# A change to a kernel

A Trainium2 kernel in raw Bass. Each change is traced through the code before it is run; then its result is given, and at the end why.

## The inputs

From the reference program:

~~~python
kernel_name = 'mk_xattn_ffn_d1_seqx_r4_57e658'
~~~

The reference program's inputs, by name, type and shape:

~~~text
x: float32 [4, 512, 256]
ctx_1024: float32 [4, 1601, 256]
L0_xattn_Wq: float32 [256, 256]
L0_xattn_bq: float32 [256]
L0_xattn_Wk: float32 [256, 256]
L0_xattn_bk: float32 [256]
L0_xattn_Wv: float32 [256, 256]
L0_xattn_bv: float32 [256]
L0_xattn_Wo: float32 [256, 256]
L0_xattn_bo: float32 [256]
L0_ffn_gate_w: float32 [8, 256]
L0_ffn_w_up: float32 [8, 768, 256]
L0_ffn_w_down: float32 [8, 256, 384]
L0_ffn_sg_gate: float32 [384, 256]
L0_ffn_sg_up: float32 [384, 256]
L0_ffn_sg_down: float32 [256, 384]
~~~

## The kernel

This version passes the check below. Parts that the changes do not touch are left out, as marked.

~~~python
from contextlib import ExitStack
import concourse.bass as bass
from concourse import mybir
P = 128
F32 = mybir.dt.float32
F32R = mybir.dt.float32r
BF16 = mybir.dt.bfloat16
I32 = mybir.dt.int32
ALU = mybir.AluOpType
ACT = mybir.ActivationFunctionType
AX = mybir.AxisListType
NUM_HEADS = 16
# ... lines 13 to 15 left out
DMA = 16
def build(nc, x, ctxT, wqT, bq, wkT, bk, wvT, bv, woT, bo, gwT, wupT, wdnT, sgT, suT, sdT, out):
    B, S, D = x.shape
    H = NUM_HEADS
    DK = D // H
    HG = P // 32
    NG = H // HG
    HH = P // DK
    C = D // P
    QT = S // P
    N = B * S
    T = N // P
    E = gwT.shape[1]
    HALF = sgT.shape[1]
    M = HALF // P
    TOP_K = 2
    NT = (TOP_K * N + E * (P - 1)) // P
    NT += 1 - NT % 2
    assert M == B - 1
    NJ = TOP_K * T
    NCOL = 2
    NX = 4
    WHO = 2 * TOP_K
# ... lines 39 to 41 left out
    Q_PART = (0, 0, 1, 1, 0, 2)
    K_PART = (0, 1, 0, 1, 2, 0)
    ROWS = DK * len(Q_PART)
    PAIR_OF_ONES = 1.0 + 0x3F80 * 2.0 ** -23
    assert S == 512 and D == 256 and H == 2 * HH and ROWS == 96
    with ExitStack() as ctx:
        def sb(name, shape, dt=F32):
            return ctx.enter_context(nc.sbuf_tensor(name, shape, dt))
# ... lines 50 to 55 stand in the diff
        pv_bank = Bk[:, 3, :]
        xs_all = sb("x_res", [P, T, D])
# ... lines 58 to 63 stand in the diff
        gw = sb("gate_w", [P, C, 32])
        ident = sb("ident", [P, P])
        identb = sb("identb", [P, P], BF16)
        maskb = sb("maskb", [P, P], BF16)
# ... lines 68 to 80 left out
        KB = 256
        REGION = 140 * KB
        with nc.sbuf_tensor("attention", [P, REGION], F32) as attention:
            pass
        MOE = 39 * KB
# ... lines 86 to 104 stand in the diff
            lo = used[0]
            used[0] += words
            assert used[0] <= size[0], used[0] / KB
            return region[0][:, lo:lo + words]
        def parts_of(tensor, words):
            region[0], size[0], used[0] = tensor, words, 0
# ... lines 111 to 141 left out
        xn2 = part(T * D).rearrange("p (t d) -> p t d", t=T)
        xn2T = part(C * N).rearrange("p (c n) -> p c n", c=C)
        sg = part(M * S).rearrange("p (m n) -> p m n", m=M)
        lgT = sg[:, 0, :]
        TE = T * E
        parts_of(moe, MOE)
        part(2 * 2 * M * P)
# ... lines 149 to 154 stand in the diff
            return part(TE).rearrange("p (t e) -> p t e", e=E)
        lg, io, io8, oh1, oh2, ra, rb, rslot = (te() for _ in range(8))
        selb = part(TE // 2).bitcast(BF16).rearrange("p (t e) -> p t e", e=E)
        m1, m2, i1, i2, dl, ex, sm = (part(T) for _ in range(7))
        k128 = part(E * T).rearrange("p (e k) -> p e k", e=E)
        upto = part(E * E).rearrange("p (a b) -> p a b", a=E)
        tot, tiles_of, ends, base = (part(E) for _ in range(4))
# ... lines 162 to 167 left out
        own_lo = part(NJ).rearrange("p (k t) -> p k t", k=TOP_K)
        who = part(T * WHO).rearrange("p (t i) -> p t i", t=T)
        io_slot = part(P // 2).bitcast(BF16)
        io_tile = part(NT)
# ... lines 172 to 186 stand in the diff
        mean_done = sem("mean_done")
        val_ready, part1_ready, rem_ready, part2_ready, parts_ready = (sem(n) for n in
            ("val_ready", "part1_ready", "rem_ready", "part2_ready", "parts_ready"))
        rows_in = [sem(f"rows_in{g}") for g in range(NG)]
        mpart_step, mparts_ready, max_in = (sem(n) for n in
            ("mpart_step", "mparts_ready", "max_in"))
        bo_added = sem("bo_added")
        pv_full, pv_free = sem("pv_full"), sem("pv_free")
        a_full, a_free, b_full, b_free = sem("a_full"), sem("a_free"), sem("b_full"), sem("b_free")
        p_masked, rc_ready, pool_turns = sem("p_masked"), sem("rc_ready"), sem("pool_turns")
        lt_full, lt_read, lg_read, logits_full, route, d_ready, ex_ready, sel_ready = (sem(n) for n in
            ("lt_full", "lt_read", "lg_read", "logits_full", "route", "d_ready", "ex_ready", "sel_ready"))
        rank_full, rank_read = sem("rank_full"), sem("rank_read")
        rconsts, experts_known = sem("rconsts"), sem("experts_known")
        hot_built, hot_full, lists_ready = sem("hot_built"), sem("hot_full"), sem("lists_ready")
        s_up, s_sg, s_h, s_y, s_yfree = (sem(n) for n in ("s_up", "s_sg", "s_h", "s_y", "s_yfree"))
        e_in = [sem(f"e_in{i}") for i in range(NX)]
        added = [sem("added0"), sem("added1")]
        dn_hi, dn_lo, e_hThi = sem("dn_hi"), sem("dn_lo"), sem("e_hThi")
        hot_read, ld_dn = sem("hot_read"), sem("ld_dn")
# ... lines 207 to 213 stand in the diff
        def heads_in_pair(k):
            return max(2, min(HG, 1024 // ((k + 1) * P)) & ~1)
        def heads_in_bank(k):
            return 1 if k < 2 else min(HG, 512 // (S - k * P))
# ... lines 218 to 225 left out
        SLOT = [("R", 0), ("PV", 0), ("R", 1), ("PV", 1), ("R", 2),
# ... lines 227 to 236 left out
        NA = len(A_TILES)
# ... lines 238 to 241 left out
        B_LAST = B_ATT + B * B_PER - B_SLOT - 1 - NA
        B_LN2 = [B_LAST, B_LAST + C, B_LAST + 2 * C + NA, B_LAST + 3 * C + NA]
        assert B == 4
        assert A_PER % 2 == 0 and B_PER % 3 == 0 and B_SLOT % 3 == 0
        def bank(par):
            return Bk[:, (par - B) % 3, :]
# ... lines 248 to 257 stand in the diff
        @block.sync
        def _(sp):
            x_t = x.rearrange("b (k p) d -> b p k d", p=P)
            def load_x(b):
                sp.dma_start(xs_all[:, b * QT:(b + 1) * QT, :], x_t[b]).then_inc(ld_x[b], DMA)
            def load_ctx(b, done):
                sp.dma_start(cT[:, :, b * S:(b + 1) * S],
                             ctxT[b].rearrange("(c p) n -> p c n", p=P)[:, :, 0:S]).then_inc(done, DMA)
            load_x(0)
            sp.dma_start(wk, wkT.rearrange("(c p) n -> p c n", p=P)).then_inc(ld_k, DMA)
            load_ctx(0, ld_k)
            sp.dma_start(wq, wqT.rearrange("(c p) n -> p c n", p=P)).then_inc(ld_q, DMA)
            sp.dma_start(bqc, bq).then_inc(ld_q, DMA)
# ... lines 271 to 275 left out
            def stack_part(g, u, a, part):
                half, mine = g // 2, slice(g % 2 * 64, g % 2 * 64 + 64)
                heads = slice(g % 2 * HG, g % 2 * HG + HG)
                dst, order = ((qstack, Q_PART), (kstack, K_PART))[a]
# ... lines 280 to 295 left out
            sp.dma_start(wo, woT.rearrange("(c p) n -> p c n", p=P)).then_inc(ld_o, DMA)
            sp.dma_start(bo_bc, bo.partition_broadcast(P)).then_inc(ld_o, DMA)
            stack(2, 1)
            stack(3, 1)
# ... lines 300 to 305 stand in the diff
                if not final:
                    stack(0, 2 * b + 2)
                if not final:
                    sp.wait_ge(b_full, n_b + B_SLOT)
                    stack(1, 2 * b + 2)
                if final:
                    sp.wait_ge(max_in, DMA * NG * B)
                    sp.wait_ge(pads, 6)
                    for w, w_dram in ((wsg[:], sgT), (wsu[:], suT), (wsd[:], sdT), (gw[:, :, 0:E], gwT)):
                        sp.dma_start(w, w_dram.rearrange("(c p) n -> p c n", p=P)).then_inc(ld_moe, DMA)
                    for rows in acc:
                        sp.dma_start(rows[0:N].rearrange("(t p) d -> p t d", p=P),
                                     zeros[:, 0:D].rearrange("p (o d) -> p o d", o=1).to_broadcast([P, T, D])
                                     ).then_inc(acc_zeroed, DMA)
                else:
                    stack(2, 2 * b + 3)
                    sp.wait_ge(b_full, n_b + 3 * B_SLOT)
# ... lines 323 to 328 stand in the diff
                batch(b, False)
            batch(B - 1, True)
            def rows_of(dram, b):
                return dram[b * S:(b + 1) * S, 0:D].rearrange("(k p) d -> p k d", p=P)
            for b in range(B - 1):
                sp.wait_ge(xs_ready, B + b + 1)
                sp.dma_start(rows_of(xn_d, b), xn2[:, b * QT:(b + 1) * QT, :]).then_inc(xn_stored, DMA)
            sp.wait_ge(a_free, A_ALL)
# ... lines 337 to 345 stand in the diff
                for b in range(B):
                    sp.dma_start(y_sum[i][:, b * QT:(b + 1) * QT, :], rows_of(acc[i], b)).then_inc(y_in[i][b], DMA)
            sp.wait_ge(stored, DMA * 2 * B)
        @block.gpsimd
        def _(pool):
# ... lines 351 to 353 left out
            g.affine_select(out=ident[:], in_=ident[:], compare_op=ALU.not_equal, fill=1.0, base=0,
                            pattern=[[-1, P]], channel_multiplier=1).then_inc(consts, 1)
# ... lines 356 to 376 left out
            def add_bo(b):
                rows = xs_all[:, bass.ds(b * QT, QT), :]
# ... lines 379 to 419 left out
            g.iota(io, [[0, T], [1, E]], base=0, channel_multiplier=0,
                   allow_small_or_imprecise_dtypes=True).then_inc(rconsts, 1)
            g.iota(io8, [[0, T], [1, E]], base=E, channel_multiplier=0,
# ... lines 423 to 432 stand in the diff
                g.iota(dst, pattern, base=base, channel_multiplier=per_partition,
                       allow_small_or_imprecise_dtypes=True).then_inc(rconsts, 1)
            count(io_slot, [[1, P]], 0, 0)
            count(io_tile, [[1, NT]], 0, 0)
# ... lines 437 to 442 stand in the diff
            pool.wait_ge(who_stored, DMA)
            pool.wait_ge(lists_ready, 1)
            def rows_in_tile(t):
                g.indirect_dma_start(e_x[:, t % NX, :], None, xn_d,
                                     bass.IndirectOffsetOnAxis(token_of[:, t:t + 1], 0)).then_inc(e_in[t % NX], DMA)
            def add_rows(t):
                i = SUM_OF[t]
                if SUMS[i][t]:
                    pool.wait_ge(added[i], DMA * SUMS[i][t])
                pool_turn(e_yr, t + 2)
                g.indirect_dma_start(acc[i], bass.IndirectOffsetOnAxis(token_of[:, t:t + 1], 0),
                                     e_y[:, t % 2, :], None, compute_op=ALU.add).then_inc(added[i], DMA)
# ... lines 455 to 465 left out
        def _(pe):
            mm, tr = nc.tensor.matmul, nc.tensor.transpose
# ... lines 468 to 476 left out
            def rowmax_scores(g, j, n, par):
# ... lines 478 to 481 left out
                for i in range(heads):
                    h = g % 2 * HG + h0 + i
                    dst = pair(A, par)[:, i // in_bank, i % in_bank * w:(i % in_bank + 1) * w]
# ... lines 485 to 525 left out
            def project(par, a, half, b):
                w, src = ((wq, xnT), (wk, cT))[a]
# ... lines 528 to 558 left out
            def slot(g, count, n_b, par_b, rows=None, projection=None, wait_rows=None, order=SLOT):
                at = 0
                if projection:
                    projection(*rows)
                    at = 1
                if wait_rows:
                    pe.wait_ge(*wait_rows)
                for kind, j in order:
                    if kind == "R" and rows:
                        rowmax_scores((g + 1) % NG, j, rows[0] + at + j, rows[1] + at + j)
                    elif kind == "PV":
                        probs_v((g - 1) % NG, count - 1, j)
                    elif kind == "S":
                        if j == 0 and order is FIRST:
                            pe.wait_ge(b_free, B_GRP0)
                        if j == 0:
                            pe.wait_ge(max_in, DMA * (count + 1))
                        skip = 1 if rows and j >= MAX_AT else 0
                        scoresT(g, j, n_b + j + skip, par_b + j + skip)
                    elif kind == "MAX" and rows:
                        maxima(n_b + MAX_AT, par_b + MAX_AT, count + 2)
# ... lines 580 to 591 left out
            def logits(b):
# ... lines 593 to 595 left out
                dst = pv_bank[:, b * P:(b + 1) * P] if b < B - 1 else A[:, 3, 0:P]
# ... lines 597 to 604 left out
            def batch(b, final):
                n_a, par_a = A_PRO + b * A_PER, A_PRO
                n_b, par_b = B_ATT + b * B_PER, B_ATT
                count = b * NG
# ... lines 609 to 614 left out
                for g in range(1, NG):
# ... lines 616 to 618 left out
                    rows = None if final and g == 3 else (n_a, par_a)
# ... lines 620 to 673 left out
            gu = [(A[:, 0, :], A[:, 1, :]), (A[:, 2, :], A[:, 3, :])]
            def shared_up(b, lo=0, hi=M):
                for m in range(lo, hi):
                    n = b * M + m
                    if n > 1:
                        pe.wait_ge(s_h, n - 1)
                    for w, dst in zip((wsg, wsu), gu[n % 2]):
                        for c in range(C):
# ... lines 682 to 696 stand in the diff
            shared_up(0, 0, 1)
            pe.wait_ge(lt_read, 1)
# ... lines 699 to 712 left out
            for t in range(T):
                last = mm(Bk[:, 3, 0:E], onesb[:], selb[:, t, :], start=t == 0, stop=t == T - 1)
            last.then_inc(rank_full, 1)
# ... lines 716 to 729 stand in the diff
                    pe.wait_ge(e_xTr, t)
                for c in range(C):
                    last = tr(Bk[:, 0, c * P:(c + 1) * P], e_x[:, x, c * P:(c + 1) * P], ident[:])
# ... lines 733 to 735 left out
            def up(t, a, e):
                pe.wait_ge(e_xTr, t + 1)
                for i in range(2):
                    for c in range(C):
                        cols = bass.ds(e * (2 * HALF) + i * HALF, HALF)
                        dst = A[:, 2 * a + i, 0:HALF]
# ... lines 742 to 752 left out
            def down(t, a, e):
# ... lines 754 to 756 left out
                dst = Bk[:, 2, 0:D]
                for m in range(M):
                    mm(dst, e_hT_hi[:, a, m, :], wdn_hi[:, m, cols], start=m == 0, stop=False)
                    mm(dst, e_hT_hi[:, a, m, :], wdn_lo[:, m, cols], start=False, stop=False)
# ... lines 761 to 779 stand in the diff
                e_down = expert(t - 3)
                if more:
                    rows_t(t + 1, 1 - a, x, filled)
                hidden_t(t - 2, a)
                e_up = expert(t)
                down(t - 3, 1 - a, e_down)
                up(t, a, e_up)
            pe.wait_ge(dn_lo, 2 * M)
            LOOPS = (NT - 4) // NX
# ... lines 789 to 795 left out
            down(NT - 3, (NT - 3) % 2, e_last[0])
            hidden_t(NT - 1, (NT - 1) % 2)
# ... lines 798 to 805 stand in the diff
            copy = lambda o, i: nc.scalar.activation(o, i, ACT.Copy)
            def deviations(i, lo, hi):
                act.wait_ge(ln_step, 5 * (i + 1))
                nc.scalar.activation(std[:, lo:hi], st_a[:, lo:hi], ACT.Sqrt).then_inc(std_ready, 1)
            deviations(0, 0, QT)
            def part1(u, n, moved=None):
                if moved is not None:
                    groups, count = moved
                    for g in groups:
                        act.wait_ge(rows_in[g], DMA * 12 * count)
                for a in range(2):
                    act.wait_ge(*((val_ready, u + 1), (a_free, n + 1))[a])
                    copy(parts[:, a, 0, :], val[:, a, :]).then_inc(part1_ready, 1)
# ... lines 819 to 825 left out
            def stack_part(g, a, part):
                mine, heads = slice(g * 64, g * 64 + 64), slice(g * HG, g * HG + HG)
                dst, order = ((qstack, Q_PART), (kstack, K_PART))[a]
# ... lines 829 to 855 left out
            max_rows(MAX_0, B + 2, 0)
            part2(1)
# ... lines 858 to 865 stand in the diff
                    if rows is not None and j == MAX_AT:
                        max_rows(n, par, rows)
                        n, par = n + 1, par + 1
                    act.wait_ge(b_full, n + 1)
                    nc.scalar.activation(pT[k][:, h:h + heads, :], bank(par)[:, 0:heads * (S - k * P)],
                                         ACT.Exp).then_inc(b_free, 1)
                    n, par = n + 1, par + 1
                    if split is not None and (k, h + heads) == (1, HG):
# ... lines 874 to 879 stand in the diff
                    n = B_LN2[b] + c
                    act.wait_ge(b_full, n + 1)
                    copy(xn2T[:, c, b * S:(b + 1) * S], bank(n)).then_inc(b_free, 1)
            def p_v(g, count):
                act.wait_ge(pv_full, count + 1)
                copy(oT[:, g, :], pv_bank).then_inc(pv_free, 1)
            def batch(b, final):
                n, par = B_ATT + b * B_PER, B_ATT
                n_a = A_PRO + b * A_PER
                count = b * NG
                for g in range(1, NG):
                    u = None
                    if g != 2 and not final:
                        u, job = (2 * b + 2, n_a) if g == 1 else (2 * b + 3, n_a + 2 * A_GRP + 1)
# ... lines 894 to 900 stand in the diff
                    ln2_copies(0)
                    ln2_copies(1)
# ... lines 903 to 905 left out
                for tiles in A_TILES:
                    act.wait_ge(b_full, n + 1)
# ... lines 908 to 915 left out
            def logits_copy(i, cols, src):
                act.wait_ge(lt_full, i + 1)
                copy(lgT[:, cols], src).then_inc(lt_read, 1)
            ln2_copies(2)
            logits_copy(0, slice(0, S - P), pv_bank[:, 0:S - P])
            deviations(3, T - QT, T)
            act.wait_ge(xs_ready, 2 * B)
            nc.scalar.dma_start(xn_d[(B - 1) * S:N, 0:D].rearrange("(k p) d -> p k d", p=P),
                                xn2[:, (B - 1) * QT:T, :]).then_inc(xn_stored, DMA)
            ln2_copies(3)
            logits_copy(1, slice(S - P, S), A[:, 3, 0:P])
            act.wait_ge(d_ready, 1)
            nc.scalar.activation(ex, dl, ACT.Exp).then_inc(ex_ready, 1)
# ... lines 929 to 951 stand in the diff
                     ).then_inc(e_xhi, 1)
            def silu(t, a):
                act.wait_ge(e_up, t + 1)
                nc.scalar.activation(e_sg[:, a, :], A[:, 2 * a, 0:HALF], ACT.Silu).then_inc(e_sgr, 1)
            def hidden_t(t, a):
# ... lines 957 to 963 stand in the diff
            silu(1, 1)
            rows_t(3, 1)
            hidden_t(0, 0)
            silu(2, 0)
            def slot(t, a):
# ... lines 969 to 984 stand in the diff
                    act.wait_ge(y_added, B + c + 1)
                else:
                    act.wait_ge(s_yfree, B + c % 2 + 1)
                two = slice(2 * c, 2 * c + 2)
                nc.scalar.dma_start(o_t[:, two, :], xs_all[:, two, :]).then_inc(stored, DMA)
        @block.vector
        def _(dve):
# ... lines 992 to 1059 left out
            def rowmax(j, n, par):
                k, h, heads = R_JOBS[j]
                dve.wait_ge(a_full, n + 1)
                if k:
                    src = pair(A, par)[:, :, 0:heads // 2 * (k + 1) * P].rearrange("p a (h n) -> p a h n",
                                                                                 h=heads // 2)
                    dst = mneg[:, k, h:h + heads].rearrange("p (a h) -> p a h", a=2)
                else:
                    src = pair(A, par)[:, 0, :].rearrange("p (h n) -> p h n", h=HG)
                    dst = mneg[:, k, :]
                v.tensor_reduce(dst, src, AX.X, ALU.max, negate=True).then_inc(a_free, 1)
            def max_parts(n, g_count):
# ... lines 1072 to 1075 left out
                v.tensor_tensor(mrem, mneg, mparts[:, :, 0, :], ALU.subtract).then_inc(mpart_step, 1)
# ... lines 1077 to 1079 left out
                v.tensor_tensor(mparts[:, :, 2, :], mrem, mparts[:, :, 1, :], ALU.subtract).then_inc(mparts_ready, 1)
            for g in range(2):
                for j in range(A_GRP):
# ... lines 1083 to 1088 stand in the diff
                                ALU.subtract).then_inc(dn_lo, 1)
            def batch(b, final):
                n, par = A_PRO + b * A_PER, A_PRO
                for g in range(1, NG + 1):
# ... lines 1093 to 1095 left out
                    for j in range(A_GRP):
                        if splits and j == 0:
                            values(n, g // 2, par)
                            n, par = n + 1, par + 1
# ... lines 1100 to 1105 stand in the diff
                    moments(2, 0, T - QT, 2 * T - QT)
                    normalised(0, ln2_row(0)).then_inc(xs_ready, 1)
                    normalised(1, ln2_row(1)).then_inc(xs_ready, 1)
# ... lines 1109 to 1126 left out
                rows = xs_all[:, bass.ds(b * QT, QT), :]
# ... lines 1128 to 1148 left out
            dve.wait_ge(rconsts, 11)
            v.tensor_copy(lg, A[:, 2, :].rearrange("p (t w) -> p t w", w=32)[:, :, 0:E]).then_inc(lg_read, 1)
            dve.wait_ge(lg_read, 1)
# ... lines 1152 to 1158 stand in the diff
                v.tensor_tensor(rows, Bk[:, 2:4, :].rearrange("p a (k d) -> p (a k) d", k=2), rows,
                                ALU.add).then_inc(s_yfree, 1)
            link(v.tensor_reduce(m1, lg, AX.X, ALU.max))
# ... lines 1162 to 1209 left out
            v.tensor_scalar(own_lo, slot_lo, -1.0, io_p, ALU.mult, ALU.add)
            def per_row(col):
                return col.rearrange("p k (t o) -> p (k t) o", o=1).to_broadcast([P, NJ, NT])
            link(v.tensor_tensor(in_tile, per_row(slot_hi),
# ... lines 1214 to 1219 stand in the diff
                for j in js:
# ... lines 1221 to 1249 stand in the diff
                                e_xT_hi[:, a], ALU.subtract).then_inc(e_xTr, 1)
            def weights(t, x, first=False):
                if not first:
                    dve.wait_ge(e_wr, t - 1)
                both = e_w[:, x % 2, :]
                v.scalar_tensor_tensor(out=both, in0=e_x[:, x, D + TOP_K:D + WHO], scalar=expert_f[:, bass.ds(t, 1)],
                                       in1=e_x[:, x, D:D + TOP_K], op0=ALU.is_equal, op1=ALU.mult).then_inc(e_w2, 1)
                dve.wait_ge(e_w2, t + 1)
                v.tensor_reduce(weight_of[:, bass.ds(t, 1)], both, AX.X, ALU.add).then_inc(e_wr, 1)
            def hidden(t, a):
                dve.wait_ge(e_sgr, t + 1)
                v.tensor_tensor(e_h[:, a, :], A[:, 2 * a + 1, 0:HALF], e_sg[:, a, :], ALU.mult).then_inc(e_hr, 1)
            def hidden_lo(t, a):
                dve.wait_ge(e_hThi, t + 1)
                v.tensor_tensor(e_hT_lo[:, a], Bk[:, 1, 0:M * P].rearrange("p (c n) -> p c n", c=M),
                                e_hT_hi[:, a], ALU.subtract).then_inc(e_hTr, 1)
            def result(t, a, free=None):
                if free is not None:
                    dve.wait_ge(*free)
                dve.wait_ge(e_yf, t + 1)
                v.tensor_scalar(e_y[:, a, :], Bk[:, 2, 0:D], weight_of[:, bass.ds(t, 1)], None,
                                ALU.mult).then_inc(e_yr, 1)
# ... lines 1272 to 1286 stand in the diff
            hidden(1, 1)
            rows_lo(3, 1)
# ... lines 1289 to 1291 left out
            def slot(t, a, x, free):
                rows_lo(t + 1, 1 - a)
                weights(t + 1, x)
# ... lines 1295 to 1307 stand in the diff
            hidden(NT - 1, (NT - 1) % 2)
            hidden_lo(NT - 2, (NT - 2) % 2)
            result(NT - 3, (NT - 3) % 2, freed(NT - 3))
            hidden_lo(NT - 1, (NT - 1) % 2)
            result(NT - 2, (NT - 2) % 2, freed(NT - 2))
            result(NT - 1, (NT - 1) % 2, freed(NT - 1))
            def add_sum(i, at, ready):
# ... lines 1315 to 1323 stand in the diff
            dve.wait_ge(s_y, B)
            for i in range(2):
                dve.wait_ge(y_added, B + 2 * (B - 1) + i + 1)
                rows = xs_all[:, (B - 1) * QT + 2 * i:(B - 1) * QT + 2 * i + 2, :]
                v.tensor_tensor(rows, Bk[:, 2 + i, :].rearrange("p (k d) -> p k d", k=2), rows,
                                ALU.add).then_inc(s_yfree, 1)
# ... lines 1330 to 1360 left out
~~~

## The check

Each version is built for the chip and then run in the instruction-level simulator with its race detector on. The run must end, and the outputs must be finite and agree with the reference within bounds. A version can fail by a data race, a semaphore race, a deadlock, NaN or inf, wrong values, a read of memory that it has not written, or a refusal by the build. The simulator fills memory that was never written with NaN and refuses most reads of bytes that still belong to an earlier tile. The race detector takes semaphore waits and drains, with what follows from them, as order. Queue order serves between TensorE's matmuls and transposes, except in the row-tile case below; on another engine it does not order a compute instruction's write after an earlier compute instruction's read, whatever the distance. It also counts as data races, when nothing orders them, two engines on one PSUM bank and 32-partition quadrant, reads included; two matmuls from different row tiles of one tiling mode into one bank and quadrant; and two Pool instructions in which different Q7 cores both read or both write the same 16 partitions, the cores being counted from each operand's start partition. A wait on an engine's compute instruction covers its earlier compute instructions. Most reads of SBUF or PSUM bytes last written under another tensor's name are refused, padding included.

## Change 1, to the kernel above

~~~diff
--- before.py
+++ after.py
@@ -50,6 +50,7 @@
         def sem(name):
             return ctx.enter_context(nc.semaphore(name))
         xn_d = nc.dram_tensor("normed_rows", (N + P, D + WHO), F32, kind="Internal").ap()
+        up_lo_d = nc.dram_tensor("up_low_parts", (P, C, E * 2 * HALF), F32, kind="Internal").ap()
         acc = [nc.dram_tensor(f"sum_rows{i}", (N + P, D), F32, kind="Internal").ap() for i in range(2)]
         A = ctx.enter_context(nc.psum_tensor("set_a", [P, 4, 512], F32))
         Bk = ctx.enter_context(nc.psum_tensor("set_b", [P, 4, 512], F32))
@@ -58,6 +59,8 @@
         with nc.sbuf_tensor("w_down", [P, M, E * D], F32) as wdn:
             pass
         wdn_lo = sb("w_down_lo", [P, M, E * D], F32R)
+        with nc.sbuf_tensor("w_sg_lo", [P, C, HALF], F32R) as wsg_lo, nc.sbuf_tensor("w_su_lo", [P, C, HALF], F32R) as wsu_lo:
+            pass
         wsg = sb("w_sg", [P, C, HALF])
         wsu = sb("w_su", [P, C, HALF])
         wsd = sb("w_sd", [P, M, D])
@@ -86,19 +89,22 @@
         with nc.sbuf_tensor("e_hT_hi", [P, 2, M, P], F32R) as e_hT_hi, \
                 nc.sbuf_tensor("e_hT_lo", [P, 2, M, P], F32R) as e_hT_lo:
             pass
+        with nc.sbuf_tensor("moe_parts", [P, MOE], F32R) as moe_r:
+            pass
         moe = sb("moe", [P, MOE])
+        ROUTER = 2068
+        with nc.sbuf_tensor("router", [P, ROUTER], F32) as router:
+            pass
         e_xT_hi = sb("e_xT_hi", [P, 2, C, P], F32R)
         e_xT_lo = sb("e_xT_lo", [P, 2, C, P], F32R)
         e_x = sb("e_x", [P, NX, D + WHO])
         e_w = sb("e_w", [P, 2, TOP_K])
-        with nc.sbuf_tensor("ahead_of_router", [P, 24 * KB], F32) as ahead:
-            with nc.sbuf_tensor("router", [P, 24 * KB], F32) as router:
-                pass
-        ROUTER = 24 * KB
-        wup_hi = sb("wup_hi", [P, C, E * 2 * HALF], F32R)
         with nc.sbuf_tensor("wup", [P, C, E * 2 * HALF], F32) as wup:
             pass
+        wup_hi = sb("wup_hi", [P, C, E * 2 * HALF], F32R)
         wup_lo = sb("wup_lo", [P, C, E * 2 * HALF], F32R)
+        with nc.sbuf_tensor("up_ahead", [P, M, E * D], F32) as ahead:
+            pass
         wdn_hi = sb("w_down_hi", [P, M, E * D], F32R)
         region, size, used = [attention], [REGION], [0]
         def part(words):
@@ -149,6 +155,11 @@
         e_sg = part(2 * HALF).rearrange("p (a d) -> p a d", a=2)
         e_h = part(2 * HALF).rearrange("p (a d) -> p a d", a=2)
         e_y = xn2T[:, 0, 0:2 * D].rearrange("p (a d) -> p a d", a=2)
+        sg_end = wup[:, 0, T * D:T * D + M * S].rearrange("p (m n) -> p m n", m=M)
+        x_lo = moe_r[:, T * D:T * D + C * N].rearrange("p (c n) -> p c n", c=C)
+        x_hi = [at.rearrange("p (c n) -> p c n", c=C) for at in
+                (moe_r[:, T * D - C * S:T * D], moe_r[:, T * D + N:T * D + N + C * S])]
+        w_hi = moe_r[:, T * D + C * N:T * D + C * N + 2 * C * HALF].rearrange("p (a c n) -> p a c n", a=2, c=C)
         y_sum = [wup[:, i, 0:T * D].rearrange("p (t d) -> p t d", t=T) for i in range(2)]
         parts_of(router, ROUTER)
         def te():
@@ -172,15 +183,20 @@
         row_of = part(NJ).rearrange("p (k t) -> p k t", k=TOP_K)
         io_p = part(1)
         io_np = part(1)
-        in_tile = part(NJ * NT // 2).bitcast(BF16).rearrange("p (j t) -> p j t", j=NJ)
+        parts_of(moe, (B - 1) * QT * D)
         hot = part(NJ * P // 2)
         at_slot = hot.bitcast(BF16).rearrange("p (j i) -> p j i", j=NJ)
         tio = hot[:, 0:NT * E].rearrange("p (t e) -> p t e", e=E)
         tcmp = hot[:, NT * E:2 * NT * E].rearrange("p (t e) -> p t e", e=E)
+        in_tile = part(NJ * NT // 2).bitcast(BF16).rearrange("p (j t) -> p j t", j=NJ)
+        size[0] = T * D
         at_tile = part(NJ * NCOL * NT // 2).bitcast(BF16).rearrange("p (j c t) -> p j c t", j=NJ, c=NCOL)
         ld_x = [sem(f"ld_x{b}") for b in range(B)]
-        ld_k, ld_q, ld_ctx, ld_v, ld_o, ld_cv, ld_moe, ld_up = (sem(n) for n in
-            ("ld_k", "ld_q", "ld_ctx", "ld_v", "ld_o", "ld_cv", "ld_moe", "ld_up"))
+        ld_k, ld_q, ld_ctx, ld_v, ld_o, ld_cv, ld_moe, ld_lo = (sem(n) for n in
+            ("ld_k", "ld_q", "ld_ctx", "ld_v", "ld_o", "ld_cv", "ld_moe", "ld_lo"))
+        ld_up = [sem(f"ld_up{c}") for c in range(C)]
+        ahead_in, ahead_hi, ahead_lo, ahead_out = (sem(n) for n in ("ahead_in", "ahead_hi", "ahead_lo", "ahead_out"))
+        end_hi, end_lo = sem("end_hi"), sem("end_lo")
         consts, pads, fills, pad_rows = sem("consts"), sem("pads"), sem("fills"), sem("pad_rows")
         xn_stored, acc_zeroed = sem("xn_stored"), sem("acc_zeroed")
         st_done, ln_step, std_ready, xs_ready = sem("st_done"), sem("ln_step"), sem("std_ready"), sem("xs_ready")
@@ -207,7 +223,7 @@
         y_in = [[sem(f"y_in{i}_{c}") for c in range(B)] for i in range(2)]
         y_added = sem("y_added")
         who_ready, who_stored, e_w2, e_wr = sem("who_ready"), sem("who_stored"), sem("e_w2"), sem("e_wr")
-        up_hi, up_lo, wts_ready, e_xhi = (sem(n) for n in ("up_hi", "up_lo", "wts_ready", "e_xhi"))
+        up_hi, e_xhi = sem("up_hi"), sem("e_xhi")
         e_xt, e_xTr, e_up, e_sgr, e_hr, e_ht, e_hTr, e_yf, e_yr = (sem(n) for n in
             ("e_xt", "e_xTr", "e_up", "e_sgr", "e_hr", "e_ht", "e_hTr", "e_yf", "e_yr"))
         stored = sem("stored")
@@ -248,10 +264,17 @@
         def pair(bank_set, n):
             return bank_set[:, n % 2 * 2:n % 2 * 2 + 2, :]
         SPLITS = 8
-        EARLY = 4
+        AHEAD = 4
+        W_AHEAD = E * 2 * HALF // (B - 1)
+        assert W_AHEAD == E * D
         def piece(w, i):
             cut = C * E * 2 * HALF // SPLITS
             return w[:].rearrange("p c n -> p (c n)")[:, i * cut:(i + 1) * cut]
+        def ahead_piece(w, k):
+            c, half = divmod(k, AHEAD // C)
+            return w[:, c, half * W_AHEAD // 2:(half + 1) * W_AHEAD // 2]
+        def ahead_high(k):
+            return wdn_hi[:, C, k % 2 * W_AHEAD // 2:(k % 2 + 1) * W_AHEAD // 2]
         def down_piece(w, i):
             return w[:, i // 2, i % 2 * E * D // 2:(i % 2 + 1) * E * D // 2]
         block = ctx.enter_context(nc.Block())
@@ -300,6 +323,8 @@
             def batch(b, final):
                 n_b = B_ATT + b * B_PER
                 if not final:
+                    sp.dma_start(ahead[:, 0:C, :], wupT.rearrange("(c p) n -> p c n", p=P)[:, :, bass.ds(b * W_AHEAD, W_AHEAD)]
+                                 ).then_inc(ahead_in, DMA)
                     sp.wait_ge(a_full, A_PRO + b * A_PER - 1)
                     sp.dma_start(cV, ctxT[bass.ds(b + 1, 1)].rearrange("o (c p) n -> p (o c) n", p=P)[:, :, 0:S]
                                  ).then_inc(ld_cv, DMA)
@@ -323,6 +348,8 @@
                     stack(3, 2 * b + 3)
                     sp.dma_start(wdn[:, bass.ds(b, 1), :], wdnT[bass.ds(b * P, P)].rearrange("p (o n) -> p o n", o=1)
                                  ).then_inc(ld_dn, DMA)
+                    sp.wait_ge(ahead_lo, AHEAD * (b + 1))
+                    sp.dma_start(up_lo_d[:, :, bass.ds(b * W_AHEAD, W_AHEAD)], wdn_hi[:, 0:C, :].bitcast(F32)).then_inc(ahead_out, DMA)
             sp.wait_ge(fills, 3)
             sp.dma_start(xn_d[N:N + P, :], zeros).then_inc(pad_rows, DMA)
             with sp.Fori(0, B - 1) as b:
@@ -337,9 +364,9 @@
             sp.wait_ge(pad_rows, DMA)
             sp.wait_ge(acc_zeroed, 2 * DMA)
             for c in range(C):
-                sp.dma_start(wup[:, c, :], wupT[c * P:(c + 1) * P]).then_inc(ld_up, DMA)
-            sp.wait_ge(who_ready, TOP_K)
-            sp.dma_start(xn_d[0:N, D:D + WHO].rearrange("(t p) i -> p t i", p=P), who).then_inc(who_stored, DMA)
+                sp.dma_start(wup[:, c, :], wupT[c * P:(c + 1) * P]).then_inc(ld_up[c], DMA)
+            for c in range(C):
+                sp.dma_start(wup_lo[:, c, :].bitcast(F32), up_lo_d[:, c, :]).then_inc(ld_lo, DMA)
             sp.wait_ge(e_up, NT)
             for i in (1, 0):
                 sp.wait_ge(added[i], DMA * SUMS[i][NT])
@@ -423,10 +450,8 @@
                    allow_small_or_imprecise_dtypes=True).then_inc(rconsts, 1)
             g.iota(k128, [[0, E], [P, T]], base=0, channel_multiplier=0,
                    allow_small_or_imprecise_dtypes=True).then_inc(rconsts, 1)
-            g.iota(tio, [[1, NT], [0, E]], base=0, channel_multiplier=0,
-                   allow_small_or_imprecise_dtypes=True).then_inc(rconsts, 1)
             g.memset(upto, 1.0).then_inc(rconsts, 1)
-            pool.wait_ge(rconsts, 5)
+            pool.wait_ge(rconsts, 4)
             g.affine_select(out=upto, in_=upto, compare_op=ALU.is_ge, fill=0.0, base=0,
                             pattern=[[1, E], [-1, E]], channel_multiplier=0).then_inc(rconsts, 1)
             def count(dst, pattern, base, per_partition):
@@ -437,6 +462,9 @@
             count(row_of, [[0, TOP_K], [P, T]], -N, 0)
             count(io_p, [[0, 1]], 0, 1)
             count(io_np, [[0, 1]], N, 1)
+            pool.wait_ge(xn_stored, DMA * (B - 1))
+            pool.wait_ge(b_full, B_LN2[2] + C)
+            count(tio, [[1, NT], [0, E]], 0, 0)
             pool.wait_ge(pad_rows, DMA)
             pool.wait_ge(acc_zeroed, 2 * DMA)
             pool.wait_ge(xn_stored, DMA * B)
@@ -682,15 +710,30 @@
                             last = mm(dst, w[:, c, m * P:(m + 1) * P], xn2T[:, c, bass.ds(b * S, S)],
                                       start=c == 0, stop=c == C - 1)
                     last.then_inc(s_up, 1)
-            def shared_down(b):
-                pe.wait_ge(s_yfree, b + 1)
+            def shared_up_parts(b):
                 for m in range(M):
+                    n = b * M + m
+                    pe.wait_ge(s_h, n - 1)
+                    for i, (w_lo, dst) in enumerate(zip((wsg_lo, wsu_lo), gu[n % 2])):
+                        for c in range(C):
+                            high, low = w_hi[:, i, c, m * P:(m + 1) * P], w_lo[:, c, m * P:(m + 1) * P]
+                            rows_hi, rows_lo = x_hi[b - 2][:, c, :], x_lo[:, c, b * S:(b + 1) * S]
+                            mm(dst, high, rows_hi, start=c == 0, stop=False)
+                            mm(dst, high, rows_lo, start=False, stop=False)
+                            last = mm(dst, low, rows_hi, start=False, stop=c == C - 1)
+                    last.then_inc(s_up, 1)
+            def shared_down(b, lo=0, hi=M):
+                h = sg if b < B - 2 else sg_end
+                if lo == 0:
+                    pe.wait_ge(s_yfree, b + 1)
+                for m in range(lo, hi):
                     pe.wait_ge(s_h, b * M + m + 1)
                     for j in range(QT):
-                        last = mm(Bk[:, 2 + j // 2, (j % 2) * D:(j % 2 + 1) * D], sg[:, m, j * P:(j + 1) * P],
+                        last = mm(Bk[:, 2 + j // 2, (j % 2) * D:(j % 2 + 1) * D], h[:, m, j * P:(j + 1) * P],
                                   wsd[:, m, :], start=m == 0 and j % 2 == 0, stop=m == M - 1,
                                   skip_group_check=True)
-                last.then_inc(s_y, 1)
+                if hi == M:
+                    last.then_inc(s_y, 1)
             last = [logits(b) for b in range(B - 1)][-1]
             last.then_inc(lt_full, 1)
             pe.wait_ge(a_free, A_ALL)
@@ -716,14 +759,13 @@
             shared_up(0, 2)
             pe.wait_ge(rank_read, 2)
             shared_down(0)
-            shared_up(1)
+            shared_up(1, 0, 2)
             pe.wait_ge(hot_built, 1)
             for j in range(NJ):
                 last = mm(Bk[:, 0, 0:NCOL * NT], at_slot[:, j, :],
                           at_tile[:, j, :, :].rearrange("p c t -> p (c t)"), start=j == 0, stop=j == NJ - 1)
             last.then_inc(hot_full, 1)
-            shared_down(1)
-            shared_up(2, 0, 2)
+            shared_up(1, 2)
             def rows_t(t, a, x, filled, first=False):
                 pe.wait_ge(e_in[x], DMA * filled)
                 if not first:
@@ -761,19 +803,21 @@
                     last = mm(dst, e_hT_lo[:, a, m, :], wdn_hi[:, m, cols], start=False, stop=m == M - 1)
                 last.then_inc(e_yf, 1)
             pe.wait_ge(hot_read, 1)
+            shared_down(1, 0, 1)
             rows_t(0, 0, 0, 1, True)
-            shared_up(2, 2, 3)
+            shared_down(1, 1, 2)
             rows_t(1, 1, 1, 1)
-            shared_down(2)
+            shared_down(1, 2)
             pe.wait_ge(experts_known, 1)
             first = [expert(t) for t in range(3)]
-            pe.wait_ge(up_lo, SPLITS)
-            pe.wait_ge(s_h, (B - 1) * M)
+            pe.wait_ge(up_hi, SPLITS)
+            pe.wait_ge(ld_lo, DMA * C)
+            pe.wait_ge(s_h, (B - 2) * M)
             up(0, 0, first[0])
             rows_t(2, 0, 2, 1)
             up(1, 1, first[1])
             rows_t(3, 1, 3, 1)
-            pe.wait_ge(s_yfree, B)
+            pe.wait_ge(s_yfree, B - 1)
             hidden_t(0, 0, True)
             up(2, 0, first[2])
             def slot(t, a, x, filled, more=True):
@@ -798,8 +842,11 @@
             down(NT - 2, (NT - 2) % 2, e_last[1])
             down(NT - 1, (NT - 1) % 2, e_last[2])
             pe.wait_ge(e_hr, NT)
-            shared_up(3)
+            pe.wait_ge(end_lo, AHEAD)
+            shared_up_parts(2)
             pe.wait_ge(e_yr, NT + 1)
+            shared_down(2)
+            shared_up_parts(3)
             shared_down(3)
         @block.scalar
         def _(act):
@@ -858,8 +905,15 @@
             def down_hi(i):
                 if i == 0:
                     act.wait_ge(ld_dn, DMA * M)
+                    act.wait_ge(ahead_out, DMA * (B - 1))
                 copy(down_piece(wdn_hi, i), down_piece(wdn, i)).then_inc(dn_hi, 1)
-            def exps(n, par, pv=None, rows=None, split=None, down={}):
+            def ahead_part(b, k):
+                if k == 0:
+                    act.wait_ge(ahead_in, DMA * (b + 1))
+                if k > 1:
+                    act.wait_ge(ahead_lo, AHEAD * b + k - 1)
+                copy(ahead_high(k), ahead_piece(ahead, k)).then_inc(ahead_hi, 1)
+            def exps(n, par, pv=None, rows=None, split=None, down={}, ahead_of=None, pieces={}):
                 for j, (k, h, heads) in enumerate(S_JOBS):
                     if pv and j == MAX_AT:
                         p_v(*pv)
@@ -874,6 +928,8 @@
                         part2(split)
                     if j in down:
                         down_hi(down[j])
+                    if j in pieces:
+                        ahead_part(ahead_of, pieces[j])
                 return n, par
             def ln2_copies(b):
                 for c in range(C):
@@ -894,7 +950,8 @@
                         part1(u, job, ((2, 3), b + 1) if g == 1 else ((0, 1), b + 2))
                     n, par = exps(n, par, (g - 1, count + g - 1),
                                   None if final and g == NG - 1 else (g + 1) % NG, u,
-                                  {3: 2 * g - 2, 7: 2 * g - 1} if final else {})
+                                  {3: 2 * g - 2, 7: 2 * g - 1} if final else {},
+                                  b, {2: 2 * g - 4, 6: 2 * g - 3} if g > 1 and not final else {})
                 if final:
                     deviations(2, 0, T - QT)
                     p_v(NG - 1, count + NG - 1)
@@ -929,23 +986,25 @@
             gate = [A[:, 0, :], A[:, 2, :]]
             def shared_silu(b, m):
                 act.wait_ge(s_up, b * M + m + 1)
-                nc.scalar.activation(sg[:, m, :], gate[(b * M + m) % 2], ACT.Silu).then_inc(s_sg, 1)
+                h = sg if b < B - 2 else sg_end
+                nc.scalar.activation(h[:, m, :], gate[(b * M + m) % 2], ACT.Silu).then_inc(s_sg, 1)
             def hi_parts(pieces):
                 for i in pieces:
                     copy(piece(wup_hi, i), piece(wup, i)).then_inc(up_hi, 1)
-            for m in range(M):
-                shared_silu(0, m)
-            act.wait_ge(ld_up, DMA * C)
-            hi_parts(range(0, EARLY))
-            for m in range(M):
-                shared_silu(1, m)
-            act.wait_ge(lists_ready, 1)
-            act.wait_ge(who_stored, DMA)
-            hi_parts(range(EARLY, EARLY + 1))
-            shared_silu(2, 0)
-            hi_parts(range(EARLY + 1, EARLY + 2))
-            shared_silu(2, 1)
-            hi_parts(range(EARLY + 2, SPLITS))
+            shared_silu(0, 0)
+            shared_silu(0, 1)
+            act.wait_ge(who_ready, TOP_K)
+            nc.scalar.dma_start(xn_d[0:N, D:D + WHO].rearrange("(t p) i -> p t i", p=P), who).then_inc(who_stored, DMA)
+            shared_silu(0, 2)
+            act.wait_ge(ld_up[0], DMA)
+            hi_parts(range(0, SPLITS // 2))
+            act.wait_ge(ld_up[1], DMA)
+            hi_parts(range(SPLITS // 2, SPLITS - 2))
+            shared_silu(1, 0)
+            hi_parts(range(SPLITS - 2, SPLITS - 1))
+            shared_silu(1, 1)
+            hi_parts(range(SPLITS - 1, SPLITS))
+            shared_silu(1, 2)
             def rows_t(t, a):
                 act.wait_ge(e_xt, t + 1)
                 copy(e_xT_hi[:, a], Bk[:, 0, 0:C * P].rearrange("p (c n) -> p c n", c=C)
@@ -957,7 +1016,6 @@
                 act.wait_ge(e_ht, t + 1)
                 copy(e_hT_hi[:, a], Bk[:, 1, 0:M * P].rearrange("p (c n) -> p c n", c=M)).then_inc(e_hThi, 1)
             rows_t(0, 0)
-            shared_silu(2, 2)
             rows_t(1, 1)
             silu(0, 0)
             rows_t(2, 0)
@@ -969,16 +1027,24 @@
                 rows_t(t + 1, 1 - a)
                 hidden_t(t - 2, a)
                 silu(t, a)
-            with act.Fori(0, (NT - 5) // 2) as i:
+            PEEL = 9
+            high_of = ((x_hi[0], xn2T[:, :, 2 * S:3 * S]), (x_hi[1], xn2T[:, :, 3 * S:4 * S]),
+                       (w_hi[:, 0], wsg[:]), (w_hi[:, 1], wsu[:]))
+            for t in range(3, PEEL):
+                slot(t, t % 2)
+                if t - 4 in range(AHEAD):
+                    copy(*high_of[t - 4]).then_inc(end_hi, 1)
+            with act.Fori(0, (NT - 2 - PEEL) // 2) as i:
                 for j in range(2):
-                    slot(2 * i + 3 + j, (3 + j) % 2)
+                    slot(2 * i + PEEL + j, (PEEL + j) % 2)
             slot(NT - 2, (NT - 2) % 2)
             hidden_t(NT - 3, (NT - 3) % 2)
             silu(NT - 1, (NT - 1) % 2)
             hidden_t(NT - 2, (NT - 2) % 2)
             hidden_t(NT - 1, (NT - 1) % 2)
-            for m in range(M):
-                shared_silu(3, m)
+            for b in range(B - 2, B):
+                for m in range(M):
+                    shared_silu(b, m)
             o_t = out.rearrange("b (k p) d -> p (b k) d", p=P)
             for c in range(2 * B):
                 if c // 2 < B - 1:
@@ -1083,6 +1149,10 @@
                     n = 3 + g * A_GRP + j
                     rowmax(j, n, n)
                 max_parts(3 + (g + 1) * A_GRP, g + 1)
+            def ahead_low(b, k):
+                dve.wait_ge(ahead_hi, AHEAD * b + k + 1)
+                v.tensor_tensor(ahead_piece(wdn_hi, k), ahead_piece(ahead, k), ahead_high(k),
+                                ALU.subtract).then_inc(ahead_lo, 1)
             def down_lo(i):
                 dve.wait_ge(dn_hi, i + 1)
                 v.tensor_tensor(down_piece(wdn_lo, i), down_piece(wdn, i), down_piece(wdn_hi, i),
@@ -1100,6 +1170,9 @@
                         rowmax(j, n, par)
                         n, par = n + 1, par + 1
                     max_parts(n, b * NG + g + 2)
+                    if g in (2, 3) and not final:
+                        for k in (2 * g - 4, 2 * g - 3):
+                            ahead_low(b, k)
                 if final:
                     for i in range(2 * M):
                         down_lo(i)
@@ -1152,7 +1225,8 @@
             def shared_h(b, m):
                 dve.wait_ge(s_sg, b * M + m + 1)
                 up_ = (A[:, 1, :], A[:, 3, :])[(b * M + m) % 2]
-                v.tensor_tensor(sg[:, m, :], up_, sg[:, m, :], ALU.mult).then_inc(s_h, 1)
+                h = sg if b < B - 2 else sg_end
+                v.tensor_tensor(h[:, m, :], up_, h[:, m, :], ALU.mult).then_inc(s_h, 1)
             def shared_y(b):
                 dve.wait_ge(s_y, b + 1)
                 rows = xs_all[:, bass.ds(b * QT, QT), :]
@@ -1214,6 +1288,7 @@
                                  io_tile.rearrange("p (o t) -> p o t", o=1).to_broadcast([P, NJ, NT]),
                                  ALU.is_equal))
             shared_h(0, 2)
+            dve.wait_ge(xn_stored, DMA * B)
             v.tensor_tensor(at_tile[:, :, 0, :], in_tile, per_row(row_of), ALU.mult)
             v.tensor_tensor(at_tile[:, :, 1, :], in_tile, per_row(own_lo), ALU.mult)
             def hot_slots(js):
@@ -1221,29 +1296,18 @@
                     k, t = divmod(j, T)
                     last = v.tensor_scalar(at_slot[:, j, :], io_slot, slot_lo[:, k, t:t + 1], None, ALU.is_equal)
                 return last
-            def lo_part(i):
-                dve.wait_ge(up_hi, i + 1)
-                v.tensor_tensor(piece(wup_lo, i), piece(wup, i), piece(wup_hi, i), ALU.subtract).then_inc(up_lo, 1)
             hot_slots(range(0, T))
             shared_y(0)
             hot_slots(range(T, T + T // 2))
             shared_h(1, 0)
             hot_slots(range(T + T // 2, NJ)).then_inc(hot_built, 1)
             shared_h(1, 1)
-            lo_part(0)
-            shared_h(1, 2)
-            lo_part(1)
             dve.wait_ge(hot_full, 1)
             lists = Bk[:, 0, 0:NCOL * NT].rearrange("p (c t) -> p t c", c=NCOL)
             v.tensor_reduce(tok, lists, AX.X, ALU.add).then_inc(hot_read, 1)
             dve.wait_ge(hot_read, 1)
             v.tensor_scalar(token_of[:], tok, io_np, None, ALU.add).then_inc(lists_ready, 1)
-            shared_y(1)
-            lo_part(2)
-            shared_h(2, 0)
-            lo_part(3)
-            lo_part(EARLY)
-            shared_h(2, 1)
+            shared_h(1, 2)
             def rows_lo(t, a):
                 dve.wait_ge(e_xhi, t + 1)
                 v.tensor_tensor(e_xT_lo[:, a], Bk[:, 0, 0:C * P].rearrange("p (c n) -> p c n", c=C),
@@ -1272,15 +1336,11 @@
             def freed(t):
                 i = SUM_OF[t - 2]
                 return added[i], DMA * SUMS[i][t - 1]
-            lo_part(EARLY + 1)
             rows_lo(0, 0)
-            lo_part(EARLY + 2)
-            shared_h(2, 2)
             rows_lo(1, 1)
-            lo_part(EARLY + 3)
             weights(0, 0, True)
             weights(1, 1, True)
-            shared_y(2)
+            shared_y(1)
             hidden(0, 0)
             rows_lo(2, 0)
             weights(2, 2)
@@ -1295,13 +1355,23 @@
                 hidden_lo(t - 2, a)
                 result(t - 3, 1 - a, free)
                 hidden(t, a)
-            for t in range(3, 5):
-                slot(t, t % 2, (t + 1) % NX, None)
-            LOOPS = (NT - 7) // NX
+            def end_low(i):
+                dve.wait_ge(end_hi, i + 1)
+                dst, src, high = ((x_lo[:, :, 2 * S:3 * S], xn2T[:, :, 2 * S:3 * S], x_hi[0]),
+                                  (x_lo[:, :, 3 * S:4 * S], xn2T[:, :, 3 * S:4 * S], x_hi[1]),
+                                  (wsg_lo[:], wsg[:], w_hi[:, 0]), (wsu_lo[:], wsu[:], w_hi[:, 1]))[i]
+                v.tensor_tensor(dst, src, high, ALU.subtract).then_inc(end_lo, 1)
+            PEEL = 9
+            for t in range(3, PEEL):
+                slot(t, t % 2, (t + 1) % NX, freed(t - 3) if t > 4 else None)
+                if t - 5 in range(AHEAD):
+                    end_low(t - 5)
+            LOOPS = (NT - 1 - PEEL) // NX
             with dve.Fori(0, LOOPS) as i:
                 for j in range(NX):
-                    slot(NX * i + 5 + j, (5 + j) % 2, (6 + j) % NX, (added[j % 2], DMA * (2 * i + j // 2 + 1)))
-            for t in range(5 + NX * LOOPS, NT - 1):
+                    slot(NX * i + PEEL + j, (PEEL + j) % 2, (PEEL + 1 + j) % NX,
+                         (added[j % 2], DMA * (2 * i + 2 + j // 2 + 1)))
+            for t in range(PEEL + NX * LOOPS, NT - 1):
                 slot(t, t % 2, (t + 1) % NX, freed(t - 3))
             hidden_lo(NT - 3, (NT - 3) % 2)
             result(NT - 4, (NT - 4) % 2, freed(NT - 4))
@@ -1315,9 +1385,16 @@
                 dve.wait_ge(*ready)
                 v.tensor_tensor(xs_all[:, at, :], xs_all[:, at, :], y_sum[i][:, at, :], ALU.add).then_inc(y_added, 1)
             for m in range(M):
-                shared_h(3, m)
-                add_sum(1, slice(m * QT, (m + 1) * QT), (y_in[1][m], DMA))
+                shared_h(2, m)
+            for b in range(B - 2):
+                add_sum(1, slice(b * QT, (b + 1) * QT), (y_in[1][b], DMA))
+            shared_y(2)
+            shared_h(3, 0)
+            dve.wait_ge(s_yfree, B)
+            add_sum(1, slice(2 * QT, 3 * QT), (y_in[1][2], DMA))
+            shared_h(3, 1)
             add_sum(1, slice(T - QT, T), (y_in[1][B - 1], DMA))
+            shared_h(3, 2)
             for c in range(2 * B):
                 dve.wait_ge(y_added, c // 2 + 1)
                 add_sum(0, slice(2 * c, 2 * c + 2), (y_in[0][c // 2], DMA))
~~~

### Trace

1. The diff, hunk by hunk.
   - DRAM tensor `up_lo_d` is added.
   - `wsg_lo`/`wsu_lo` are laid over `wsg`/`wsu`, and `moe_r` over `moe`. `router` shrinks to 2068 words over `e_xT_hi` and the tensors after it. `wup` now lies over `wup_hi`, and `ahead` over `wdn_hi`.
   - `sg_end`, `x_lo`, `x_hi` and `w_hi` are views. `in_tile` and `at_tile` move into `moe`.
   - Semaphores: `ld_lo`, `ld_up[c]`, `ahead_in/hi/lo/out` and `end_hi/lo` are new; `up_lo` and `wts_ready` go.
   - `sp.batch` gains a load into `ahead` at its head and a store out of `wdn_hi` at its tail. `sp` also loads `wup_lo` from `up_lo_d`, and the `who` store moves to ACT.
   - Pool: `tio` is counted late, behind `xn_stored` and `b_full`.
   - PE: shared batch 2 moves to the end, before batch 3, and the up products of both take three-product form.
   - ACT: `ahead_part`, reordered silus, `high_of` copies in slots 4 to 7.
   - DVE: `ahead_low`, `end_low`, `PEEL` = 9, reordered tail.

2. Overlays in `moe`. P=128, D=256, S=512, N=2048, T=16, C=2, M=3, HALF=384. The `xn2`, `xn2T` and `sg` sizes sum to 4096+4096+1536 = 9728, within 9984 words, and the `x_lo` offset equals that of `xn2T` in this layout. The `parts_of` line before them is left out. `e_h` ends at 1536+768+768 = 3072. `x_hi[0]` is 3072:4096, the batch-3 rows of `xn2`. `x_hi[1]` is 6144:7168, which is c=1, batches 0 and 1 of `xn2T`. `w_hi` is 8192:9728, the place of `sg`. Can a late high part overwrite live data? ACT writes them in slots 4 to 7. PE reaches those tiles after `shared_down(1)`, and its `s_yfree` wait of `B - 1` covers that result, so the old contents are dead. This closes.

3. Names at the end. `end_low` writes `x_lo` under `moe_r` and PE reads it under `moe_r`. `wsg_lo`/`wsu_lo` are written by DVE under those names before `pe.wait_ge(end_lo, AHEAD)`, with AHEAD = 4 and four calls. `end_low(i)` waits for `end_hi` i+1, so ACT's read of the same source is over before the in-place write. `sg_end` is `wup[:, 0, 4096:5632]`, inside a row of 6144 for E=8. It is written only after `s_up` of the end phase, which on PE follows every `up`. `y_sum` takes words 0:4096 and does not touch it. This closes.

4. Counts of `rconsts`. `io`, `io8`, `k128` and `upto` give 4, so the wait of 4 holds. The affine select gives 5; `io_slot`, `io_tile`, `row_of`, `io_p` and `io_np` give 10; `tio` gives 11. DVE waits for 11. This agrees.

5. Is the new Pool wait `pool.wait_ge(xn_stored, DMA * (B - 1))` exact? It asks for 48. Three DMAs of `sp` (batches 0 to 2) and one of ACT (batch 3) increment `xn_stored` by 16 each. ACT issues its DMA after `act.wait_ge(xs_ready, 2 * B)`, and no printed line orders it behind the completion of `sp`'s third. DVE's wait for `rconsts` 11 stands before the router copy, which needs batch 3 already normalised, so the Pool wait does not hold ACT back either. Hence 48 can be met by two `sp` stores plus ACT's, or by a mix of partial increments. By the Trainium skill's DMA page, an intermediate value does not tell which DMA landed. `tio` could then overwrite `xn2` rows still being read. This is a semaphore race, reached after attention, unless an omitted line orders ACT's store.

6. The ahead path, first trip, b=0. `sp` issues `sp.dma_start(ahead[:, 0:C, :], ...)`, incrementing `ahead_in` to 16. ACT's `ahead_part(0, 0)` waits for 16 and writes `wdn_hi[:, 2, first half]`. DVE's `ahead_low(0, 0)` waits for `ahead_hi` 1 and writes `wdn_hi[:, 0, first half]` in place of `ahead`. Piece 2 waits for `ahead_lo` ≥ 1 before reusing the first half of the high slot, and piece 3 for ≥ 2. For g=2 the pieces are 0 and 1, and for g=3 they are 2 and 3. `ahead_lo` ends at 4. The handoffs between ACT and DVE hold.

7. Tail of b=0 on `sp`: `sp.wait_ge(ahead_lo, AHEAD * (b + 1))` is met at 4. Then `sp.dma_start(up_lo_d[...], wdn_hi[:, 0:C, :].bitcast(F32)).then_inc(ahead_out, DMA)` reads words 0 to 4095 of the `wdn_hi` slot (two rows of E*D = 2048).

8. Head of b=1, the next instruction of the `Fori` body: `sp.dma_start(ahead[:, 0:C, :], wupT...)`. `ahead` was released just before `wdn_hi` was allocated with the same size, so it writes the same words 0 to 4095. What orders this write after the read of step 7? The only waits on `ahead_out` are ACT's in `down_hi`, for `DMA * (B - 1)` in the final batch, and none stands on `sp`. `ahead_lo` at 4 covers DVE's writes, not the store. The wait on `a_full` comes after the load is issued. The stack waits of b=0 stand before the store. The head and tail of `batch` are printed, so no line is hidden between the two.

9. Could the queue order serve? Both DMAs are issued by SP. The Trainium skill's DMA page says nothing orders DMAs across the 16 engines and that the ordering an author has is the completion semaphore. It grants that an earlier descriptor's read is done when a later one completes, but only within one queue of one SDMA engine. The check takes only semaphore waits and drains as order, and outside TensorE does not order a write after an earlier read. So the load of b=1 races with the store of b=0, and the load of b=2 with the store of b=1. If the load wins, raw weights also reach `up_lo_d` in place of low parts.

10. Last trip. After b=2 no load follows. ACT's `down_hi(0)` waits for `ahead_out` 48, the full total of three stores, so `wdn_hi` is overwritten safely there. The store to `up_lo_d` and its later read by `sp` into `wup_lo` are linked through `ahead_out`, ACT and the final batch's signals. That chain is long but plausible.

11. Remaining PE counts. `shared_up(1, 2)` has n=5 and needs `s_h` 4, given by `shared_h(1, 0)`, which DVE issues before waiting on `hot_full`. `up(0)` needs `s_h` 6, given by `shared_h(1, 2)` after `lists_ready`. `shared_down(2)` needs `s_yfree` 3, which `shared_y(1)` gives. No cycle appears.

12. Weighing. The missing order between the `up_lo_d` store and the next `ahead` load is met at the first back edge of `sp`'s loop, during attention, and no printed wait closes it. The ambiguous `xn_stored` wait comes much later and ranks second. The forecast is a data race in SBUF.

Verdict before the run: it fails with a data race (chance of passing: 6 in 100).

### Result

The version failed with a semaphore race.

~~~text
SemaphoreRace: Activation (I-4271) increments semaphore 124:xn_stored from 48 to 64 and is not ordered after Pool (I-542)'s wait for it >= 48, which can be met by SP (I-270) (incremented it to 16), SP (I-272) (incremented it to 32), SP (I-274) (incremented it to 48) and also by SP (I-272) (incremented it to 32), SP (I-274) (incremented it to 48) and this update: on hardware the wait may pass after either.
~~~

## Trying a fix

Step 5 found this fault: Activation's I-4271 is ACT's batch-3 store, SP's I-270, I-272 and I-274 are the three `sp` stores, and Pool's I-542 is the 48 wait. The repair holds ACT's issue until the three have landed; raising Pool's count would delay `tio` instead.

~~~diff
--- before.py
+++ after.py
@@ -978,4 +978,5 @@
             deviations(3, T - QT, T)
             act.wait_ge(xs_ready, 2 * B)
+            act.wait_ge(xn_stored, DMA * (B - 1))
             nc.scalar.dma_start(xn_d[(B - 1) * S:N, 0:D].rearrange("(k p) d -> p k d", p=P),
                                 xn2[:, (B - 1) * QT:T, :]).then_inc(xn_stored, DMA)
~~~

With the new ACT wait, only the three `sp` stores can bring `xn_stored` to 48, and the update to 64 follows all of them. The stores need `xs_ready` up to 7, which ACT's preceding wait already exceeds, so no cycle appears. The total stays 64. The remaining risk is a hidden fault in the later expert or tail code, or the `ahead` reload of step 8, which the message does not mention. Chance of passing: 77 in 100.

The patched version passed the check.

The run confirms that the ACT wait closes the semaphore race and that no other fault stops this version in the check; it was not run on a chip. The patch cures the fault: ACT's update now follows the three that Pool counts. It gives up the overlap of ACT's store with unfinished `sp` stores, and ACT's later copies wait too. The unchanged `ahead` reload passed the check.

## Why change 1 failed

A wait for less than a semaphore's total needs each uncounted increment that could help fill its count to be ordered after the wait or after the counted increments. DMAs in flight that share a semaphore can fill each other's count. Before the change, Pool waited for the full 64, and `tio` lay in `router`, not over `xn2`.

A chip could be harmed: `tio` takes the first 39*8 = 312 words of `moe`, likely batch 0 rows still being stored. Corruption was not run.

The trace in hindsight. Step 5 found the reported fault from the printed increments. Step 12 went wrong in ranking it second, behind a race that the check does not report: the patched version passed with the `ahead` load and the `up_lo_d` store unchanged.

Step 8 is right that no printed semaphore wait orders the pair. Step 9 dismissed queue order too soon, and its conclusion that the load races with the store does not follow. Within one queue of one DMA engine, a later packet's write comes after an earlier packet's read, and here the store reads and the later load writes. Nothing orders different engines, so the bytes have to stay on the same engine. Both DMAs are issued by `sp` and have 128 partitions outermost on the same SBUF words; by the Trainium skill's DMA page such transfers are split over the engines by partition, so the order likely holds. Step 9's claim that the check takes only semaphore waits and drains as order left this out.

To carry over. For a wait for less than a semaphore's final total, list every DMA or instruction that increments it and check that those outside the intended count that could help fill it are ordered after the wait or after the counted increments. Before ranking a DMA race above it, ask which access comes first: within one ring, a later write follows an earlier read, but neither a read nor a write is ordered after an earlier write.
